# A change to a kernel

A Trainium2 kernel in raw Bass. Each change is traced through the code before it is run; then its result is given, and at the end why.

## The inputs

From the reference program:

~~~python
kernel_name = 'mk_vit_tower_postln_d4_tok_img768_r4_2fa9ba'
~~~

The reference program's inputs, by name, type and shape:

~~~text
x: float32 [64, 3, 96, 96]
L0_tok_W_proj: float32 [192, 768]
L0_tok_b_proj: float32 [192]
L0_attn_W_up: float32 [192, 576]
L0_attn_conv_w: float32 [288, 1, 4]
L0_attn_conv_b: float32 [288]
L0_attn_Wq: float32 [288, 288]
L0_attn_Wk: float32 [288, 288]
L0_attn_Wv: float32 [288, 288]
L0_attn_Wi: float32 [864, 8]
L0_attn_bi: float32 [8]
L0_attn_Wf: float32 [864, 8]
L0_attn_bf: float32 [8]
L0_attn_norm_w: float32 [288]
L0_attn_skip: float32 []
L0_attn_W_down: float32 [288, 192]
L0_ffn_w_in: float32 [1024, 192]
L0_ffn_g_in: float32 [192]
L0_ffn_w_out: float32 [192, 512]
L0_ffn_g_out: float32 [512]
L1_attn_w_qkv: float32 [576, 192]
L1_attn_b_qkv: float32 [576]
L1_attn_w_proj: float32 [192, 192]
L1_attn_b_proj: float32 [192]
L1_attn_projection: float32 [64, 16]
L1_ffn_ln1_g: float32 [192]
L1_ffn_ln1_b: float32 [192]
L1_ffn_qkv_w: float32 [192, 576]
L1_ffn_qkv_b: float32 [576]
L1_ffn_proj_w: float32 [192, 192]
L1_ffn_proj_b: float32 [192]
L1_ffn_ln2_g: float32 [192]
L1_ffn_ln2_b: float32 [192]
L1_ffn_gate_w: float32 [192, 8]
L1_ffn_w1: float32 [8, 192, 768]
L1_ffn_b1: float32 [8, 768]
L1_ffn_w2: float32 [8, 768, 192]
L1_ffn_b2: float32 [8, 192]
L2_attn_W_mem: float32 [192, 204]
L2_attn_conv_k: float32 [4, 1, 204]
L2_attn_W_q: float32 [192, 768]
L2_attn_theta_d_raw: float32 [1, 1, 12, 16, 4]
L2_attn_decay_slopes: float32 [12]
L2_attn_score_scale: float32 [12]
L2_attn_tanh_scale: float32 [12]
L2_attn_W_re: float32 [12, 16, 96]
L2_attn_W_im: float32 [12, 16, 96]
L2_attn_norm_scale: float32 [1, 1, 12, 16]
L2_attn_gate_W: float32 [192, 12]
L2_attn_gate_b: float32 [12]
L2_attn_skip_down_W: float32 [192, 48]
L2_attn_skip_up_W: float32 [48, 1152]
L2_attn_highway_scale: float32 [1, 1, 12, 1]
L2_attn_out_W: float32 [576, 192]
L2_ffn_gate_w: float32 [16, 192]
L2_ffn_shared_wg: float32 [2, 192, 768]
L2_ffn_shared_wu: float32 [2, 192, 768]
L2_ffn_shared_wd: float32 [2, 768, 192]
L2_ffn_wg: float32 [16, 192, 768]
L2_ffn_wu: float32 [16, 192, 768]
L2_ffn_wd: float32 [16, 768, 192]
L3_attn_w_in: float32 [576, 192]
L3_attn_w_out: float32 [192, 192]
L3_ffn_router_w: float32 [192, 8]
L3_ffn_wi: float32 [8, 192, 768]
L3_ffn_wo: float32 [8, 768, 192]
~~~

## The kernel

This version passes the check below. Parts that the changes do not touch are left out, as marked.

~~~python
from contextlib import ExitStack
import concourse.bass as bass
from concourse import mybir
F32 = mybir.dt.float32
BF16 = mybir.dt.bfloat16
ALU = mybir.AluOpType
ACT = mybir.ActivationFunctionType
AX = mybir.AxisListType.X
AXY = mybir.AxisListType.XY
D = 192
CH = 96
IMG = 36
T = 3 * IMG
NT = 22
G = 2
# ... lines 16 to 23 left out
FF = 512
ROUND = 12582912.0
class Lane:
# ... lines 27 to 29 left out
    def need(self, *sems):
        for s in sems:
# ... lines 32 to 44 left out
class Stage:
    def __init__(self, nc, name, cst):
        self.nc, self.name, self.ctx = nc, name, ExitStack()
        self.psum, self.bank, self.cst = cst.get("psum"), 0, cst
        self.own, self.before = [], cst.get("semaphores", [])
# ... lines 50 to 74 left out
    def sems(self, *names):
        return [self.sem(n) for n in names]
# ... lines 77 to 86 left out
        self.nc, self.ctx, self.cst = nc, ExitStack(), cst
# ... lines 88 to 103 left out
def credit(eng, *sems):
    for s in sems:
# ... lines 106 to 127 left out
class Norm:
    def __init__(self, S, h, hx):
# ... lines 130 to 134 left out
        self.done, self.var, self.root, self.inv = S.sems("n_done", "n_var", "n_root", "n_inv")
# ... lines 136 to 206 left out
def stage_tok(nc, A, h, cst):
    K = 768 // 128
    with Stage(nc, "tok", cst) as S:
# ... lines 210 to 212 left out
        py = S.ps([128, 4, 512])
        s_w, s_const, s_y, s_h = S.sems("w", "const", "y", "h")
        s_x = S.sems(*(f"x{p}" for p in range(NP)))
# ... lines 216 to 246 left out
def clear_rows(sp, cst):
    sp.dma_start(cst["xs"].rearrange("(a p) n -> p a n", p=128),
                 cst["zeros"][:].unsqueeze(1).broadcast_to([128, MAXB * BLOCK // 128, D])).then_inc(cst["clean"], 16)
# ... lines 250 to 262 left out
    wgx = S.sb("wgx", [CH + 1, 2, 128])
    wd = S.sb("wd", [CH, MC, D])
    cw = S.sb("cw", [CH, MC, 4])
    cb = S.sb("cb", [CH, MC])
    nw = S.sb("nw", [CH, MC])
    skip = S.sb("skip", [CH, 1])
    first0 = S.sb("first0", [NH, C])
    firstneg = S.sb("firstneg", [NH, C])
    left = S.sb("left", [128, C])
    right = S.sb("right", [128, G, 4, T])
    pick = S.sb("pick", [128, 4, T])
    bufs = (wup, wupT, wq, wk, wv, wqT, wkT, wvT, wgq, wgk, wgv, wgx, wd, cw, cb, nw, skip, first0, firstneg, left, right, pick)
    return bufs, [
        (wup[:], A["ml_wup"].rearrange("(k p) n -> p k n", p=CH)),
        (wv[:], A["ml_wv"].rearrange("(k p) n -> p k n", p=CH)),
        (wqT[:], A["ml_wqT"].rearrange("(k p) n -> p k n", p=128)),
        (wkT[:], A["ml_wkT"].rearrange("(k p) n -> p k n", p=128)),
        (wvT[:], A["ml_wvT"].rearrange("(k p) n -> p k n", p=CH)),
        (wgq[:], A["ml_wgq"].rearrange("(k p) n -> p k n", p=128)),
        (wgk[:], A["ml_wgk"].rearrange("(k p) n -> p k n", p=128)),
        (wgv[:], A["ml_wgv"].rearrange("(k p) n -> p k n", p=CH)),
        (wupT[:], A["ml_wupT"].rearrange("(k p) n -> p k n", p=CH)),
        (wgx[CH:CH + 1, 1], A["ml_bif"]),
        (wq[:], A["ml_wq"].rearrange("(k p) n -> p k n", p=CH)),
        (wk[:], A["ml_wk"].rearrange("(k p) n -> p k n", p=CH)),
        (wd[:], A["ml_wd"].rearrange("(k p) n -> p k n", p=CH)),
        (cw[:], A["ml_cw"].rearrange("(k p) n -> p k n", p=CH)),
        (cb[:], A["ml_cb"]), (nw[:], A["ml_nw"]),
        (skip[:], bcast(A["ml_skip"], CH)),
        (first0[:], A["first0"]), (firstneg[:], A["firstneg"]),
        (left[:], A["ml_left"]), (right[:].rearrange("p u j n -> p (u j n)"), A["ml_right"]),
        (pick[:].rearrange("p j n -> p (j n)"), A["ml_pick"])]
def stage_mlstm(nc, A, h, cst):
    NH, DH, INNER, MC = 8, 36, 288, 3
    QS = DH ** -0.5
    ident = cst["ident"]
    with Stage(nc, "ml", cst) as S:
        (wup, wupT, wq, wk, wv, wqT, wkT, wvT, wgq, wgk, wgv, wgx, wd, cw, cb, nw, skip, first0, firstneg,
         left, right, pick) = cst["ahead"]["ml"]
        wgm = S.sb("wgm", [CH, MC, 128])
        wmean = S.sb("wmean", [CH, MC * NH])
        hT = S.sb("hT", [CH + 1, 2, 2, C])
        xm = S.sb("xm", [CH, MC, C])
        zr = S.sb("zr", [CH, MC, C])
        xc = S.sb("xc", [CH, MC, C])
        xs = S.sb("xs", [CH, MC, C])
        sz = S.sb("sz", [CH, MC, C])
        scale = S.sb("scale", [CH, 2, MC, C])
        shift = S.sb("shift", [CH, 2, MC, C])
        vs = S.sb("vs", [T, 2, G, NH, DH + 1])
        qT = S.sb("qT", [128, 4, C])
        kT = S.sb("kT", [128, 4, C])
        gf = S.sb("gf", [NH, 6, C])
        gm = S.sb("gm", [128, C])
        thr = S.sb("thr", [T, G, NH])
        dd = S.sb("dd", [T, G, 2, 4 * T])
        cc = S.sb("cc", [T, G, 2, 4 * T])
        hn = S.sb("hn", [T, G, NH, DH])
        sq = S.sb("sq", [T, G, NH, DH])
        sm = S.sb("sm", [T, 6, G, NH])
        y = S.sb("y", [CH, MC, C])
        rest = Rest(S, h, ((0, 8), (8, 16), (16, NT)))
        bank = lambda b: S.psum[:, b, :]
        (s_w, s_fix, s_mean, s_wv, p_wg, c_wgm, p_wgx, s_gate, p_A, c_A, p_up, c_xm, c_z, c_conv, c_xs, c_sz, g_y,
         p_v, c_v, g_f, g_e, g_l, g_line, g_i, g_m, g_t, g_r, p_q, c_q, p_k, c_k, p_t, c_thr, p_d, c_e, p_s, c_c,
         p_o, n_sum, c_sq, n_line, n_var, n_ln, n_root, c_hn, p_hn, y_line, c_y, p_y, c_add) = S.sems(
            *("w fix mean wv p_wg c_wgm p_wgx gate p_A c_A p_up c_xm c_z c_conv c_xs c_sz g_y "
              "p_v c_v g_f g_e g_l g_line g_i g_m g_t g_r p_q c_q p_k c_k p_t c_thr p_d c_e p_s c_c "
              "p_o n_sum c_sq n_line n_var n_ln n_root c_hn p_hn y_line c_y p_y c_add").split())
        def cols(u):
            return slice(u * T, u * T + T)
        def pair(b, n, rows=CH):
            return bank(b)[0:rows, 0:n * C].rearrange("p (m n) -> p m n", n=C)
        def heads(b):
            return S.psum[0:T, b:b + G, 0:NH * 37].rearrange("p u (h n) -> p u h n", n=37)
        with nc.Block() as block:
            @block.sync
            def _(sp):
                S.arrived(sp, s_w)
                S.clear_before(sp)
                clear_rows(sp, cst)
            @block.gpsimd
            def _(pool):
                def products(p):
                    pool.wait_ge(c_xs, MC * (p + 1))
                    pool.wait_ge(c_sz, p + 1)
                    if p:
                        pool.wait_ge(g_r, p)
                    if p >= 2:
                        pool.wait_ge(c_y, p - 1)
                    pool.tensor_tensor(scale[:, p % 2], sz[:], nw[:].unsqueeze(2).broadcast_to([CH, MC, C]), ALU.mult)
                    F.then(pool.tensor_scalar(shift[:, p % 2], xs[:], skip[:, 0:1], None, ALU.mult))
                    pool.tensor_tensor(shift[:, p % 2], shift[:, p % 2], sz[:], ALU.mult).then_inc(g_y, 1)
                def spread_peaks(p):
                    pool.wait_ge(g_y, p + 1)
                    pool.wait_ge(g_m, 2 * p + 2)
                    for a in range(2):
                        r = slice(64 * a, 64 * a + NH)
                        ins = pool.tensor_tensor(right[r], gm[r, :].rearrange("p (u n) -> p u n", u=G).unsqueeze(2).broadcast_to([NH, G, 4, T]),
                                                 pick[r].unsqueeze(1).broadcast_to([NH, G, 4, T]), ALU.mult)
                    ins.then_inc(g_r, 1)
                F = Chain(pool, s_fix)
                F.then(pool.memset(hT[CH:CH + 1], 1.0))
                F.then(pool.memset(vs[:], 1.0))
                F.then(pool.memset(wgx[0:CH], 0.0))
                for p in range(NP):
                    products(p)
                    spread_peaks(p)
            @block.tensor
            def _(pe):
                def turn(p):
                    if p:
                        pe.wait_ge(c_v, p)
                    for k in range(2):
                        for u in range(G):
                            o = k * C + u * T
                            ins = pe.transpose(bank(0)[0:CH, o:o + T], h[:, 2 * p + u, k * CH:(k + 1) * CH], ident[0:T, 0:T])
                    ins.then_inc(p_A, 1)
                def up(p):
                    pe.wait_ge(c_A, p + 1)
                    if p:
                        pe.wait_ge(c_v, p)
                    for m in range(2 * MC):
                        if p and m == 4:
                            pe.wait_ge(c_q, 2 * p - 1)
                            pe.wait_ge(g_i, p)
                        o = m % 2 * C
                        for k in range(2):
                            ins = pe.matmul(bank((0, 1, 4)[m // 2])[0:CH, o:o + C], wup[:, k, m * CH:(m + 1) * CH], hT[0:CH, p % 2, k, :],
                                            start=(k == 0), stop=(k == 1))
                        if m % 2:
                            ins.then_inc(p_up, 1)
                def values(p):
                    pe.wait_ge(c_xm, 2 * p + 2)
                    pe.wait_ge(c_z, 2 * p + 1)
                    for u in range(G):
                        if p:
                            pe.wait_ge(c_e, 4 * (p - 1) + u + 1)
                        for k in range(MC):
                            ins = pe.matmul(bank(u)[0:T, 0:INNER], xm[:, k, cols(u)], wv[:, k, :], start=(k == 0), stop=(k == MC - 1))
                    ins.then_inc(p_v, 1)
                def project(p, w, b0, done, gate):
                    for m in range(4):
                        o = m % 2 * C
                        for k in range(MC):
                            pe.wait_ge(c_xs, MC * p + k + 1)
                            ins = pe.matmul(bank(b0 + m // 2)[:, o:o + C], w[:, k, m * 128:(m + 1) * 128], xs[:, k, :],
                                            start=(k == 0), stop=(k == MC - 1 and not (gate and m == 0)))
                        if gate and m == 0:
                            for k in range(2):
                                n = CH + k
                                ins = pe.matmul(bank(b0)[:, 0:C], wgx[0:n, k, :], hT[0:n, p % 2, k, :], start=False, stop=(k == 1))
                        if m % 2:
                            ins.then_inc(done, 1)
                def queries(p):
                    if p:
                        pe.wait_ge(c_e, 4 * p)
                    project(p, wq, 4, p_q, True)
                def keys(p):
                    if p:
                        pe.wait_ge(c_c, 4 * p)
# ... lines 424 to 690 left out
                    here = h[:, 2 * p:2 * p + 2, :]
                    dve.tensor_tensor(here, here, bank(5)[0:T, 0:G * D].rearrange("p (u n) -> p u n", u=G), ALU.add).then_inc(c_add, 1)
                    dve.wait_ge(c_add, p + 1)
                    for u in range(G):
                        rest.look(dve, 2 * p + u)
                Y = Chain(dve, y_line)
                dve.wait_ge(s_w, 1)
                per = wv[:].rearrange("p k (h n) -> p (k h) n", n=DH)
                W = Chain(dve, s_mean)
                W.then(dve.tensor_reduce(wmean[:], per, AX, ALU.add))
                W.then(dve.tensor_scalar(wmean[:], wmean[:], 1.0 / DH, None, ALU.mult))
                dve.tensor_tensor(per, per, wmean[:].unsqueeze(2).broadcast_to([CH, MC * NH, DH]), ALU.subtract).then_inc(s_wv, 1)
                conv(0)
                dve.wait_ge(p_wg, 1)
                dve.tensor_copy(wgm[:].rearrange("p m n -> p (m n)"), bank(3)[0:CH, 0:MC * 128]).then_inc(c_wgm, 1)
                mixed = bank(2)[0:CH, 0:MC * 128].rearrange("p (m n) -> p m n", n=128)
                for e in range(2):
                    dve.tensor_copy(wq[:, :, 64 * e:64 * e + NH], mixed[:, :, 64 * e:64 * e + NH])
                dve.wait_ge(s_fix, 3)
                values(0)
                dve.wait_ge(p_wgx, 1)
                dve.tensor_copy(wgx[0:CH].rearrange("p k n -> p (k n)"), bank(5)[0:CH, 0:2 * 128]).then_inc(s_gate, 1)
                forget(0)
                decay(0)
                keys(0)
                conv(1)
                for p in range(NP):
                    more = p + 1 < NP
                    weigh(p)
                    if more:
                        values(p + 1)
                    variances(p)
                    if more:
                        forget(p + 1)
                    normalise(p)
                    if more:
                        decay(p + 1)
                        keys(p + 1)
                    gated(p)
                    if p + 2 < NP:
                        conv(p + 2)
                    add(p)
                    if p in (4, 8):
                        rest.gather(dve, (p - 4) // 4)
                    if p in (6, 10):
                        rest.apply(dve, (p - 6) // 4)
                rest.gather(dve, 2)
                rest.apply(dve, 2)
def weights_bitffn(S, A):
    w1 = S.sb("w1", [CH, 2, 2 * FF])
    w2 = S.sb("w2", [128, 4, D])
    gi = S.sb("gi", [T, D])
    go = S.sb("go", [T, FF])
    return (w1, w2, gi, go), [
        (w1[:], A["bf_w1"].rearrange("(k p) n -> p k n", p=CH)), (w2[:], A["bf_w2"].rearrange("(k p) n -> p k n", p=128)),
        (gi[:], bcast(A["bf_gi"], T)), (go[:], bcast(A["bf_go"], T))]
def stage_bitffn(nc, A, h, cst):
    TOP = 127.0 / 1e-5
    ident, side, half = cst["ident"], cst["side"], cst["half"]
    with Stage(nc, "bf", cst) as S:
        w1, w2, gi, go = cst["ahead"]["bf"]
        w1b = S.sb("w1b", [CH, 2, 2 * FF], BF16)
        w2b = S.sb("w2b", [128, 4, D], BF16)
        ones = S.sb("ones", [128, 128])
        rnd = S.sb("rnd", [128, 2])
        wsum = S.sb("wsum", [128, 2])
        wsc = S.sb("wsc", [128, 4])
        xT = S.sb("xT", [CH, 2, 2, C], BF16)
        sg = S.sb("sg", [T, G, FF])
        y = S.sb("y", [T, 2, G, FF])
        pg = S.sb("pg", [T, 3, G, FF])
        yT = S.sb("yT", [128, G, 4, T], BF16)
        sq = S.sb("sq", [T, 2, FF])
        hq = S.sb("hq", [T, 2, D])
        col = S.sb("col", [T, 2, 8, NT])
        SUM, PEAK, RSTD, RW, STEP, INV, SCALE, DEQ = range(8)
        groups = ((0, 4), (4, 12), (12, NT))
        rest = Rest(S, h, ((0, 8), (8, 16), (16, NT)))
        bank = lambda b: S.psum[:, b, :]
        (s_w, s_fix, s_line, w_abs, w_sum, a_w, w_ready, v_in, g_in, a_si, g_ri, v_qi, g_di, g_line, a_xs, p_xT, c_xT, p_H,
         a_sg, v_y, a_sq, g_p, g_rm, v_qm, g_dm, a_ys, p_yT, c_yT0, c_yT1, p_out, v_add) = S.sems(
            *("w fix line w_abs w_sum a_w w_ready v_in g_in a_si g_ri v_qi g_di g_line a_xs p_xT c_xT p_H "
              "a_sg v_y a_sq g_p g_rm v_qm g_dm a_ys p_yT c_yT0 c_yT1 p_out v_add").split())
        c_yT = (c_yT0, c_yT1)
        def first(i, a, b):
            return col[:, 0, i, a:b]
        def second(i, a, b):
            return col[:, 1, i, a:b]
        def group_of(t):
            return [a <= t < b for a, b in groups].index(True)
        with nc.Block() as block:
            @block.sync
            def _(sp):
                S.arrived(sp, s_w)
                S.clear_before(sp)
                S.load_ahead(sp)
            @block.gpsimd
            def _(pool):
                L = Chain(pool, g_line)
                def spreads(of, a, b, j, width):
                    L.then(pool.tensor_scalar(of(RSTD, a, b), of(SUM, a, b), 1.0 / width, 1e-6, ALU.mult, ALU.add))
                    L.then(pool.tensor_tensor(of(RSTD, a, b), of(RSTD, a, b), half[0:T, 0:b - a], ALU.pow))
                    return pool.tensor_scalar(of(RW, a, b), of(RSTD, a, b), wsc[0:T, j:j + 1], None, ALU.mult)
                def scaled(of, a, b):
                    return pool.tensor_tensor(of(DEQ, a, b), of(INV, a, b), of(RW, a, b), ALU.mult)
                def inputs(g):
                    a, b = groups[g]
                    pool.tensor_tensor(side[:, a:b, :], h[:, a:b, :], gi[:].unsqueeze(1).broadcast_to([T, b - a, D]),
                                       ALU.mult).then_inc(g_in, 1)
                def inputs_scaled(g):
                    a, b = groups[g]
                    pool.wait_ge(a_si, b)
                    spreads(first, a, b, 0, D).then_inc(g_ri, 1)
                def inputs_back(g):
                    a, b = groups[g]
                    pool.wait_ge(v_qi, g + 1)
                    scaled(first, a, b).then_inc(g_di, 1)
                def products(t):
                    p, u = t // G, t % G
                    pool.wait_ge(v_y, t + 1)
                    if p >= 3:
                        pool.wait_ge(p_yT, t - 5)
                    pool.tensor_tensor(pg[:, p % 3, u], y[:, p % 2, u], go[:], ALU.mult).then_inc(g_p, 1)
                def level(g, a, b):
                    pool.wait_ge(rest.root, g + 1)
                    for t in range(a, b):
                        rest.level(pool, t)
                pool.memset(ones[:], 1.0).then_inc(s_fix, 1)
                pool.memset(rnd[:, 0:1], ROUND).then_inc(s_fix, 1)
                pool.memset(rnd[:, 1:2], -ROUND).then_inc(s_fix, 1)
                pool.wait_ge(s_w, 1)
                inputs(1)
                pool.wait_ge(w_ready, 1)
                for g in range(2):
                    inputs_scaled(g)
                for g in range(2):
                    inputs_back(g)
                for p in range(NP + 2):
                    if 1 <= p <= NP:
                        pool.wait_ge(v_qm, p)
                        scaled(second, 2 * p - 2, 2 * p).then_inc(g_dm, 1)
                    if p < NP:
                        products(2 * p)
                        products(2 * p + 1)
                        pool.wait_ge(a_sq, 2 * p + 2)
                        spreads(second, 2 * p, 2 * p + 2, 1, FF).then_inc(g_rm, 1)
                    if p == 0:
                        inputs(2)
                    if p == 1:
                        inputs_scaled(2)
                    if p == 2:
                        inputs_back(2)
                    if p == 7:
                        rest.power(pool, 0)
                        level(0, 0, 8)
                    if p == NP:
                        rest.power(pool, 1)
                        level(1, 8, 16)
                rest.power(pool, 2)
                level(2, 16, 19)
            @block.tensor
            def _(pe):
                def turn(p):
                    pe.wait_ge(a_xs, G * p + 2)
                    if p:
                        pe.wait_ge(c_xT, p)
                    for c in range(2):
                        for u in range(G):
                            o = c * C + u * T
                            ins = pe.transpose(bank(6)[0:CH, o:o + T], side[:, G * p + u, c * CH:(c + 1) * CH], ident[0:T, 0:T])
                    ins.then_inc(p_xT, 1)
                def hidden(t):
                    p, u = t // G, t % G
                    pe.wait_ge(c_xT, p + 1)
                    if t >= 2:
                        pe.wait_ge(v_y, t - 1)
                    for part in (1, 0):
                        for c in range(2):
                            ins = pe.matmul(bank(2 * u + part)[0:T, :], xT[:, p % 2, c, u * T:u * T + T],
                                            w1b[:, c, part * FF:(part + 1) * FF], start=(c == 0), stop=(c == 1))
                    ins.then_inc(p_H, 1)
                def turn_y(t):
                    p, u = t // G, t % G
                    pe.wait_ge(a_ys, t + 1)
                    if p:
                        pe.wait_ge(c_yT[u], p)
                    for m in range(4):
                        ins = pe.transpose(bank(4 + u)[:, m * T:m * T + T], pg[:, p % 3, u, m * 128:(m + 1) * 128], ident[0:T, 0:T])
                    ins.then_inc(p_yT, 1)
                def output(t):
                    p, u = t // G, t % G
                    pe.wait_ge(c_yT[u], p + 1)
                    if p:
                        pe.wait_ge(v_add, 2 * p)
                    for m in range(4):
                        ins = pe.matmul(bank(7)[0:T, u * D:u * D + D], yT[:, u, m, :], w2b[:, m, :], start=(m == 0), stop=(m == 3))
                    ins.then_inc(p_out, 1)
                pe.wait_ge(s_fix, 3)
                pe.wait_ge(w_abs, 1)
                pe.matmul(bank(7)[:, 0:1], ones[0:CH, :], wsum[0:CH, 0:1], start=True, stop=True)
                pe.matmul(bank(7)[:, 1:2], ones[:], wsum[:, 1:2], start=True, stop=True).then_inc(w_sum, 1)
                turn(0)
                pe.wait_ge(w_ready, 1)
                for p in range(NP + 2):
                    if p < NP:
                        hidden(2 * p)
                    if p >= 2:
                        turn_y(2 * p - 4)
                    if p < NP:
                        hidden(2 * p + 1)
                    if p >= 2:
                        turn_y(2 * p - 3)
                    if p + 1 < NP:
                        turn(p + 1)
                    if p >= 2:
                        output(2 * p - 4)
                        output(2 * p - 3)
            @block.scalar
            def _(act):
                def squares(g):
                    a, b = groups[g]
                    for t in range(a, b):
                        if t >= 2:
                            act.wait_ge(a_si, t - 1)
# ... lines 915 to 927 left out
                def gated(t):
                    u = t % G
                    act.wait_ge(p_H, t + 1)
                    act.wait_ge(g_di, group_of(t) + 1)
                    if t >= 2:
                        act.wait_ge(v_y, t - 1)
                    act.activation(sg[:, u], bank(2 * u + 1)[0:T, :], ACT.Silu, scale=first(DEQ, t, t + 1)).then_inc(a_sg, 1)
                def power(t):
                    act.wait_ge(v_y, t + 1)
                    if t >= 2:
                        act.wait_ge(a_sq, t - 1)
                    act.activation(sq[:, t % 2], y[:, t // G % 2, t % G], ACT.Square, accum_out=second(SUM, t, t + 1)).then_inc(a_sq, 1)
                def requantised(t):
                    p, u = t // G, t % G
                    act.wait_ge(v_qm, p + 1)
                    act.activation(pg[:, p % 3, u], pg[:, p % 3, u], ACT.Identity, bias=rnd[0:T, 0:1],
                                   scale=second(SCALE, t, t + 1)).then_inc(a_ys, 1)
                def turned_y(t):
                    p = t // G
                    act.wait_ge(p_yT, t + 1)
                    if p:
                        act.wait_ge(p_out, t - 1)
                    act.activation(yT[:, 0].rearrange("p m n -> p (m n)"), bank(4)[:, 0:4 * T], ACT.Identity,
                                   bias=rnd[:, 1:2]).then_inc(c_yT[0], 1)
                act.preload_act_table_set("silu_and_others")
                squares(0)
                act.wait_ge(s_w, 1)
                act.wait_ge(s_fix, 3)
                squares(1)
                act.wait_ge(w_sum, 2)
                act.activation(w1[:], w1[:], ACT.Identity, bias=rnd[0:CH, 0:1], scale=wsc[0:CH, 2:3]).then_inc(a_w, 1)
                act.activation(w2[:], w2[:], ACT.Identity, bias=rnd[:, 0:1], scale=wsc[:, 3:4]).then_inc(a_w, 1)
                quantised(0)
                turned(0)
                quantised(1)
                for p in range(NP + 2):
                    if 1 <= p <= NP:
                        requantised(2 * p - 2)
                        requantised(2 * p - 1)
                    if p < NP:
                        gated(2 * p)
                    if p >= 2:
                        turned_y(2 * p - 4)
                    if p < NP:
                        power(2 * p)
                        gated(2 * p + 1)
                    if p + 1 < NP:
                        turned(p + 1)
                    if p < NP:
                        power(2 * p + 1)
                    if p == 0:
                        squares(2)
                    if p + 2 < NP:
                        quantised(p + 2)
            @block.vector
            def _(dve):
                L = Chain(dve, s_line)
                def steps(of, a, b):
                    L.then(dve.tensor_scalar(of(STEP, a, b), of(PEAK, a, b), 1.0 / 127, 1e-30, ALU.mult, ALU.max))
                    L.then(dve.reciprocal(of(INV, a, b), of(STEP, a, b)))
                def scales(of, a, b):
                    L.then(dve.scalar_tensor_tensor(of(SCALE, a, b), of(RSTD, a, b), TOP, of(INV, a, b), ALU.mult, ALU.min))
                    return dve.reciprocal(of(INV, a, b), of(SCALE, a, b))
                def inputs(g):
                    a, b = groups[g]
                    if g == 0:
                        dve.tensor_tensor(side[:, a:b, :], h[:, a:b, :], gi[:].unsqueeze(1).broadcast_to([T, b - a, D]),
                                          ALU.mult).then_inc(v_in, 1)
                        dve.wait_ge(v_in, 1)
                    else:
                        dve.wait_ge(g_in, g)
                    L.then(dve.tensor_reduce(first(PEAK, a, b), side[:, a:b, :], AX, ALU.max, apply_absolute_value=True))
                    steps(first, a, b)
                def inputs_scaled(g):
                    a, b = groups[g]
                    dve.wait_ge(g_ri, g + 1)
                    scales(first, a, b).then_inc(v_qi, 1)
                def gated(t):
                    p, u = t // G, t % G
                    dve.wait_ge(a_sg, t + 1)
                    if p >= 2:
                        dve.wait_ge(a_sq, t - 3)
                        dve.wait_ge(g_p, t - 3)
                    dve.scalar_tensor_tensor(y[:, p % 2, u], bank(2 * u)[0:T, :], first(DEQ, t, t + 1), sg[:, u], ALU.mult,
                                             ALU.mult).then_inc(v_y, 1)
                def peaks(p):
                    a, b = 2 * p, 2 * p + 2
                    dve.wait_ge(g_p, b)
                    L.then(dve.tensor_reduce(second(PEAK, a, b), pg[:, p % 3], AX, ALU.max, apply_absolute_value=True))
                    steps(second, a, b)
                    dve.wait_ge(g_rm, p + 1)
                    scales(second, a, b).then_inc(v_qm, 1)
                def turned_y(t):
                    p = t // G
                    dve.wait_ge(p_yT, t + 1)
                    if p:
                        dve.wait_ge(p_out, t - 1)
                    dve.tensor_scalar(yT[:, 1].rearrange("p m n -> p (m n)"), bank(5)[:, 0:4 * T], ROUND, None,
                                      ALU.subtract).then_inc(c_yT[1], 1)
                def add(p):
                    dve.wait_ge(p_out, 2 * p + 2)
                    dve.wait_ge(g_dm, p + 1)
                    for t in (2 * p, 2 * p + 1):
                        dve.scalar_tensor_tensor(h[:, t, :], bank(7)[0:T, t % G * D:t % G * D + D], second(DEQ, t, t + 1), h[:, t, :],
                                                 ALU.mult, ALU.add).then_inc(v_add, 1)
                    for t in (2 * p, 2 * p + 1):
                        dve.wait_ge(v_add, t + 1)
                        rest.look(dve, t)
                dve.wait_ge(s_w, 1)
                dve.tensor_reduce(wsum[0:CH, 0:1], w1[:].rearrange("p k n -> p (k n)"), AX, ALU.add, apply_absolute_value=True)
                L.then(dve.tensor_reduce(wsum[:, 1:2], w2[:].rearrange("p k n -> p (k n)"), AX, ALU.add, apply_absolute_value=True))
                dve.sem_inc(w_abs, 1)
                inputs(0)
                dve.wait_ge(w_sum, 1)
                for j, size in enumerate((2 * FF * D, FF * D)):
                    L.then(dve.tensor_scalar(wsc[:, j:j + 1], bank(7)[:, j:j + 1], 1.0 / size, 1e-5, ALU.mult, ALU.max))
                L.then(dve.reciprocal(wsc[:, 2:4], wsc[:, 0:2]))
                dve.sem_inc(w_sum, 1)
                inputs(1)
                for j, (w, wb) in enumerate(((w1, w1b), (w2, w2b))):
                    dve.wait_ge(a_w, j + 1)
                    L.then(dve.tensor_scalar(w[:], w[:], ROUND, 1.0, ALU.subtract, ALU.min))
                    L.then(dve.tensor_scalar(wb[:], w[:], -1.0, None, ALU.max))
                dve.sem_inc(w_ready, 1)
                inputs_scaled(0)
                inputs_scaled(1)
                for p in range(NP + 3):
                    if p >= 3:
                        add(p - 3)
                    if p == 6:
                        rest.gather(dve, 0)
                    if p == 10:
                        rest.gather(dve, 1)
                    if 1 <= p <= NP:
                        peaks(p - 1)
                    if p < NP:
                        gated(2 * p)
                    if 2 <= p <= NP + 1:
                        turned_y(2 * p - 3)
                    if p < NP:
                        gated(2 * p + 1)
                    if p == 1:
                        inputs(2)
                    if p == 2:
                        inputs_scaled(2)
                rest.gather(dve, 2)
                dve.wait_ge(rest.root, 3)
                for t in range(19, NT):
                    rest.level(dve, t)
def weights_performer(S, A):
    wqk = S.sb("wqk", [CH + 1, 2, 2 * D])
    wv = S.sb("wv", [CH + 1, 2, D])
    wo = S.sb("wo", [CH + 1, 2, D])
    proj = S.sb("proj", [CH, 128])
    bufs = (wqk, wv, wo, proj)
    return bufs, [
        (wqk[0:CH], A["pf_wqk"].rearrange("(k p) n -> p k n", p=CH)), (wqk[CH:CH + 1, 1], A["pf_bqk"]),
        (wv[0:CH], A["pf_wv"].rearrange("(k p) n -> p k n", p=CH)), (wv[CH:CH + 1, 1], A["pf_bv"]),
        (wo[0:CH], A["pf_wo"].rearrange("(k p) n -> p k n", p=CH)), (wo[CH:CH + 1, 1], A["pf_bo"]),
        (proj[:], A["pf_proj"])]
class Rest:
    def __init__(self, S, h, groups):
        self.h, self.groups, self.K = h, groups, None
        self.st = S.sb("rst", [T, NT, 6])
        self.mv = S.sb("rmv", [T, NT, 2])
        self.vt = S.sb("rvt", [T, 2, NT])
        self.var_out, self.r, self.half = S.cst["hvar"], S.cst["hr"], S.cst["half"]
        self.seen, self.var, self.root, self.line = S.sems("r_seen", "r_var", "r_root", "r_line")
    def look(self, dve, t):
        dve.bn_stats(self.st[:, t, :], self.h[:, t, :]).then_inc(self.seen, 1)
    def gather(self, dve, g):
        a, b = self.groups[g]
        if self.K is None:
            self.K = Chain(dve, self.line)
        dve.wait_ge(self.seen, b)
        for t in range(a, b):
            ins = dve.bn_aggr(self.mv[:, t, :], self.st[:, t, :])
        self.K.then(ins)
        dve.tensor_scalar(self.vt[:, 0, a:b], self.mv[:, a:b, 1], LN_EPS, None, ALU.add).then_inc(self.var, 1)
        dve.tensor_copy(self.var_out[:, a:b], self.mv[:, a:b, 1])
    def power(self, pool, g):
        a, b = self.groups[g]
        pool.wait_ge(self.var, g + 1)
        pool.tensor_tensor(self.r[:, a:b], self.vt[:, 0, a:b], self.half[0:T, 0:b - a], ALU.pow).then_inc(self.root, 1)
    def level(self, eng, t):
        eng.tensor_scalar(self.h[:, t, :], self.h[:, t, :], self.mv[:, t, 0:1], self.r[:, t:t + 1], ALU.subtract, ALU.mult)
    def scalar(self, act, g):
        a, b = self.groups[g]
        act.wait_ge(self.var, g + 1)
        act.activation(self.r[:, a:b], self.vt[:, 0, a:b], ACT.Sqrt).then_inc(self.root, 1)
    def apply(self, dve, g):
        a, b = self.groups[g]
        r, v, tmp = self.r[:, a:b], self.vt[:, 0, a:b], self.vt[:, 1, a:b]
        dve.wait_ge(self.root, g + 1)
        self.K.then(dve.reciprocal(r, r))
        polish(dve, self.K.then, r, v, tmp)
        for t in range(a, b):
            dve.tensor_scalar(self.h[:, t, :], self.h[:, t, :], self.mv[:, t, 0:1], self.r[:, t:t + 1], ALU.subtract, ALU.mult)
def stage_performer(nc, A, h, cst):
    NH, DH, GR, M = 12, 16, 3, 64
    ident, same = cst["ident"], cst["same"]
    with Stage(nc, "pf", cst) as S:
        (wqk, wv, wo, proj) = cst["ahead"]["pf"]
        hT = S.sb("hT", [CH + 1, 2, 2, C])
        q = S.sb("q", [CH, 2, C])
        k_ = S.sb("k", [CH, 2, C])
        fq = S.sb("fq", [128, 2, GR, 2, C])
        fk = S.sb("fk", [128, 2, GR, 2, C])
        vz = S.sb("vz", [T, 2, G, 6, 2, 32])
        half = S.sb("half", [T, 2, 32])
        aa = S.sb("aa", [T, 2, 4, GR, T])
        rd = S.sb("rd", [CH, 2, 2 * T])
        oT = S.sb("oT", [CH + 1, 2, 2, C])
        rest = Rest(S, h, ((0, 8), (8, 16), (16, NT)))
        bank = lambda b: S.psum[:, b, :]
        PO, BX, BY = 5, 6, 7
        (s_w, s_fix, s_half, p_A, c_A, p_q, c_q, p_k, c_k, p_v, c_v, p_fq, c_fq, p_fk, c_rl, c_fk, p_a, c_a,
         p_o, c_rd, c_o, p_y, c_y) = S.sems(
            *"w fix half p_A c_A p_q c_q p_k c_k p_v c_v p_fq c_fq p_fk c_rl c_fk p_a c_a p_o c_rd c_o p_y c_y".split())
        def cols(u):
            return slice(u * T, u * T + T)
        with nc.Block() as block:
# ... lines 1150 to 1161 left out
            def _(pe):
# ... lines 1163 to 1210 left out
                def products(t):
                    p, u = t // G, t % G
                    pe.wait_ge(c_fq, GR * (p + 1))
                    pe.wait_ge(c_fk, GR * (p + 1))
                    if t:
                        pe.wait_ge(c_a, 4 * t)
                    for m in range(2):
                        for j in range(GR):
                            for e in range(2):
                                r = slice(64 * e, 64 * e + 64)
                                ins = pe.matmul(bank(2 * m + e)[0:T, j * T:j * T + T], fk[r, p % 2, j, m, cols(u)],
                                                fq[r, p % 2, j, m, cols(u)], start=(j == 0), stop=True, skip_group_check=True)
                        ins.then_inc(p_a, 1)
# ... lines 1224 to 1259 left out
                for p in range(NP):
# ... lines 1261 to 1263 left out
                    products(2 * p)
                    if more:
                        queries(p + 1)
                    products(2 * p + 1)
# ... lines 1268 to 1385 left out
class Moments:
    def __init__(self, S, name, src, mv):
# ... lines 1388 to 1390 left out
        self.seen, self.var, self.root, self.ready = S.sems(*(f"{name}_{n}" for n in ("seen", "var", "root", "ready")))
# ... lines 1392 to 1432 left out
def stage_attention(nc, A, h, cst):
    NH, DH, GR = 12, 16, 3
    ident, smask, side = cst["ident"], cst["smask"], cst["side"]
    with Stage(nc, "at", cst) as S:
# ... lines 1437 to 1451 left out
        after = Moments(S, "after", side, cst["mv"])
        bank = lambda b: S.psum[:, b, :]
        SC, TR, PO, BX, BY = (0, 1, 2), (3, 4), 5, 6, 7
        (s_w, s_fix, s_ready, s_line, s_var, s_root, s_r2, s_xn, p_A, c_A, p_q, c_q, p_k, c_k, p_v, c_v, p_s, c_mx, c_sub, c_e,
         p_t, c_t, p_o, c_rd, c_o, p_y, c_y) = S.sems(
            *"w fix ready line var root r2 xn p_A c_A p_q c_q p_k c_k p_v c_v p_s c_mx c_sub c_e p_t c_t p_o c_rd c_o p_y c_y".split())
# ... lines 1458 to 1722 left out
def make_route(kind):
    E, TOP = {"gelu": (8, 2), "swiglu": (16, 2), "relu": (8, 1)}[kind]
    def stage_route(nc, A, h, cst):
        ident, side, mv, picks, gates, xT = [cst[k] for k in ("ident", "side", "mv", "picks", "gates", "xT")]
        gelu = kind == "gelu"
        with Stage(nc, "rt_" + kind, cst) as S:
# ... lines 1729 to 1747 left out
            (s_w, s_hx, s_done, c_xn, p_T, c_T, c_xT, p_l, v, c_d, c_e, c_g, p_g, c_gT, p_b, c_b) = S.sems(
                *"w hx done c_xn p_T c_T c_xT p_l v c_d c_e c_g p_g c_gT p_b c_b".split())
            s_dve = S.sems("dve0", "dve1")
# ... lines 1751 to 1889 left out
def make_dispatch(kind):
    E, TOP = {"gelu": (8, 2), "swiglu": (16, 2), "relu": (8, 1)}[kind]
    NB = block_count(kind)
    def stage_dispatch(nc, A, h, cst):
        picks, slots, owner = cst["picks"], cst["slots"], cst["owner"]
        rows = cst["side"] if kind == "gelu" else h
        with Stage(nc, "dp_" + kind, cst) as S:
            iota = S.sb("iota", [T, 16])
            before = S.sb("before", [T, T])
# ... lines 1899 to 1909 left out
            s_w, v, c_m, p_m, c_slot = S.sems("w", "v", "c_m", "p_m", "c_slot")
# ... lines 1911 to 1967 left out
def make_combine(kind):
    TOP, NB = {"gelu": 2, "swiglu": 2, "relu": 1}[kind], block_count(kind)
    def stage_combine(nc, A, h, cst):
        slots, gates = cst["slots"], cst["gates"]
        with Stage(nc, "cb_" + kind, cst) as S:
# ... lines 1973 to 1975 left out
            s_add, s_shared = S.sems("add", "shared")
# ... lines 1977 to 2019 left out
def make_blocks(kind):
# ... lines 2021 to 2032 left out
    def stage_blocks(nc, A, h, cst):
        ident, owner = cst["ident"], cst["owner"]
        w2all = cst["ahead"]["w2" + kind]
        with Stage(nc, "bl_" + kind, cst) as S:
# ... lines 2037 to 2046 left out
            s_w = S.sems(*(f"w1{i}" for i in range(DEEP)))
            s_x = S.sems(*(f"x{i}" for i in range(DEEP)))
            s_st = S.sems("st0", "st1")
            s_all, s_w2, p_T, c_T, s_up, s_silu, s_hid, s_dn, c_y = S.sems(*"all w2 p_T c_T up silu hid dn c_y".split())
# ... lines 2051 to 2193 left out
def stage_shared(nc, A, h, cst):
# ... lines 2195 to 2197 left out
    with Stage(nc, "shared", cst) as S:
# ... lines 2199 to 2204 left out
        s_w = S.sems("w0", "w1")
        s_up, s_silu, s_hid, s_dn, s_acc = S.sems("up", "silu", "hid", "dn", "acc")
# ... lines 2207 to 2324 left out
def stage_spectral(nc, A, h, cst):
# ... lines 2326 to 2331 left out
    with Stage(nc, "sp", cst) as S:
# ... lines 2333 to 2356 left out
        (s_w, s_fix, s_line, s_wj, s_exp, a_exp, s_theta, p_A, c_A, g_s, p_z, c_z, z_line, c_th, c_lp, c_pw, c_tanh, p_x, c_x,
         p_q, c_q, g_phi, g_kw, v_kv, c_abs, c_sin, c_cos, v_cx, p_cs, c_mul, c_cs, g_add, f_line, v_ov, p_oT, c_oT,
         p_yg, c_sg, p_yv, c_yv, p_y, c_y) = S.sems(
            *("w fix line wj exp a_exp theta p_A c_A g_s p_z c_z z_line c_th c_lp c_pw c_tanh p_x c_x "
              "p_q c_q g_phi g_kw v_kv c_abs c_sin c_cos v_cx p_cs c_mul c_cs g_add f_line v_ov p_oT c_oT "
              "p_yg c_sg p_yv c_yv p_y c_y").split())
# ... lines 2363 to 2368 left out
        with nc.Block() as block:
# ... lines 2370 to 2612 left out
            def _(dve):
# ... lines 2614 to 2640 left out
                def products(p, u):
                    dve.wait_ge(p_cs, G * p + u + 1)
                    dve.wait_ge(c_q, G * p + u + 1)
                    if p:
                        dve.wait_ge(v_ov, p)
                    re, im = banks(4 * u), banks(4 * u + 2)
                    q = lambda r: qs[:, u, r].unsqueeze(1).broadcast_to([T, 2, HF])
                    dve.tensor_scalar(den[:, u], bank(4 * u)[0:T, HF:HF + NH], 1e-4, None, ALU.max)
                    for part, (x, y) in enumerate(((re, im), (im, re))):
                        dve.tensor_tensor(halves(pr[:, u, part, 0]), x, q(0), ALU.mult)
                        dve.tensor_tensor(halves(pr[:, u, part, 1]), y, q(1), ALU.mult).then_inc(c_mul, 1)
# ... lines 2652 to 2719 left out
                for p in range(NP):
                    more = p + 1 < NP
                    products(p, 0)
                    products(p, 1)
# ... lines 2724 to 2749 left out
def stage_quantised(nc, A, h, cst):
# ... lines 2751 to 2754 left out
    with Stage(nc, "qa", cst) as S:
# ... lines 2756 to 2787 left out
        (s_w, s_fix, s_line, s_max, s_gp, s_ready, s_tm, p_A, c_A, p_q, c_q, p_k, c_k, p_v, c_v, a_z, c_z, g_line, g_v, p_s, c_s,
         c_int, v_mx, g_sub, c_exp, v_sum, v_rp, p_vb, c_vb0, c_vb1, g_p0, g_p1, a_r, p_t, c_t0, c_t1, p_o, c_o, a_h, g_h,
         a_c, c_cT, p_y, c_y, a_y, v_y, g_r, s_st, a_root, a_n, a_q, g_q, p_T, v_h, v_nr) = S.sems(
            *("w fix line max gp ready tm p_A c_A p_q c_q p_k c_k p_v c_v a_z c_z g_line g_v p_s c_s "
              "c_int v_mx g_sub c_exp v_sum v_rp p_vb c_vb0 c_vb1 g_p0 g_p1 a_r p_t c_t0 c_t1 p_o c_o a_h g_h "
              "a_c c_cT p_y c_y a_y v_y g_r st a_root a_n a_q g_q p_T v_h v_nr").split())
        c_vb, g_p, c_t = (c_vb0, c_vb1), (g_p0, g_p1), (c_t0, c_t1)
# ... lines 2795 to 2809 left out
        with nc.Block() as block:
# ... lines 2811 to 2815 left out
            def _(pool):
# ... lines 2817 to 2837 left out
                for p in range(NP):
                    e = E[:, G * p + 1].rearrange("p i j n -> p (i j) n")
                    pool.tensor_tensor(e, e, wide(rp[:, p, NH:2 * NH], NH), ALU.mult).then_inc(g_p[1], 1)
# ... lines 2841 to 2846 left out
                for p in range(NP):
                    pool.wait_ge(v_y, p + 1)
# ... lines 2849 to 2854 left out
            def _(pe):
# ... lines 2856 to 2905 left out
                def turn_p(t):
# ... lines 2907 to 2909 left out
                    else:
                        pe.wait_ge(g_p[0], p + 1)
# ... lines 2912 to 2976 left out
            def _(act):
# ... lines 2978 to 2999 left out
                def lifted(p):
                    act.wait_ge(g_p[1], p + 1)
# ... lines 3002 to 3073 left out
            def _(dve):
# ... lines 3075 to 3125 left out
                def shares(p):
                    e = E[:, G * p].rearrange("p i j n -> p (i j) n")
                    dve.tensor_tensor(e, e, wide(rp[:, p, 0:NH], NH), ALU.mult).then_inc(g_p[0], 1)
# ... lines 3129 to 3139 left out
                def fixed(p):
                    dve.wait_ge(a_y, p + 1)
                    dve.tensor_scalar(yf[:, :, pair(p)], yf[:, :, pair(p)], ROUND, sc[0:CH, Y_:Y_ + 1], ALU.subtract,
                                      ALU.mult).then_inc(v_y, 1)
# ... lines 3144 to 3311 left out
def tower(nc, A, out, h_in=None):
    cst = {}
    with Stage(nc, "tower", cst) as S:
# ... lines 3315 to 3330 left out
        s_c, s_z, s_out = S.sems("const", "zeros", "out")
# ... lines 3332 to 3334 left out
        cst["got"] = S.sems(*(f"got{i}" for i in range(WAY)))
        cst["semaphores"] = []
        cst["consts"] = [(cst[k][:], A[k]) for k in loaded]
        with nc.Block() as block:
# ... lines 3339 to 3343 left out
            def _(sp):
                if h_in is not None:
                    sp.wait_ge(s_z, 1)
                    clear_rows(sp, cst)
# ... lines 3348 to 3514 left out
~~~

## The check

Each version is built for the chip and then run in the instruction-level simulator with its race detector on. The run must end, and the outputs must be finite and agree with the reference within bounds. A version can fail by a data race, a semaphore race, a deadlock, NaN or inf, wrong values, a read of memory that it has not written, or a refusal by the build. The simulator fills memory that was never written with NaN and refuses most reads of bytes that still belong to an earlier tile.

## Change 1, to the kernel above

~~~diff
--- before.py
+++ after.py
@@ -340,7 +340,6 @@
             def _(sp):
                 S.arrived(sp, s_w)
                 S.clear_before(sp)
-                clear_rows(sp, cst)
             @block.gpsimd
             def _(pool):
                 def products(p):
~~~

### Trace

1. The diff has one hunk, in the `@block.sync` body of `stage_mlstm`. It deletes `clear_rows(sp, cst)` after `S.arrived(sp, s_w)` and `S.clear_before(sp)`. Touched through the helper: DRAM buffer `cst["xs"]`, source tile `cst["zeros"]`, semaphore `cst["clean"]`. No SBUF tile, PSUM bank, shape or index of the mLSTM stage changes.

2. What the removed call does. `clear_rows` issues `sp.dma_start(cst["xs"].rearrange("(a p) n -> p a n", p=128), cst["zeros"][:]...broadcast_to([128, MAXB * BLOCK // 128, D])).then_inc(cst["clean"], 16)`. One call writes zeros into all MAXB * BLOCK rows of the shared row buffer and raises `clean` by 16. The call itself contains no wait, so no wait leaves with it. What leaves is one full write of `cst["xs"]` and one step 0 -> 16 of `clean`.

3. Name check: is the local `xs = S.sb("xs", [CH, MC, C])` in this stage the thing cleared? No. The helper uses `cst["xs"]`, whose rearrange has D columns and 128-row groups, while the local `xs` is an SBUF tile read by `project` and `products`. Its counting by `c_xs` (`pool.wait_ge(c_xs, MC * (p + 1))`, from 3 at p=0 up to 3*NP at the last pair) does not involve the removed DMA. The mLSTM arithmetic is unaffected.

4. Does another wait inside the mLSTM stage depend on the sync queue past this point? Loads are handled by `S.arrived(sp, s_w)`, which stays, and `dve.wait_ge(s_w, 1)` has its source there. `s_fix` reaches its 3 from three pool memsets. Nothing printed in the stage names `clean`. So this stage still ends.

5. Who else performs the clear? The printed calls are this one and the one in `tower`, whose guard is `if h_in is not None: sp.wait_ge(s_z, 1); clear_rows(sp, cst)`. The signature is `def tower(nc, A, out, h_in=None)`. With the default, as in a run that starts from the image inputs through `stage_tok`, that branch emits nothing. In the printed lines a full run therefore has exactly one clear, the deleted one. The guarded call reads as a substitute for runs that enter part-way with a given `h_in`.

6. Could an unprinted clear remain, in `stage_tok` or a later stage? The printed sync body of `stage_bitffn` holds only `arrived`, `clear_before` and `load_ahead`. Bodies of tok, performer, attention and the route stages are left out, so this is not excluded by sight. No printed line shows one.

7. Who needs the zeros? `make_dispatch` takes `rows`, `picks`, `slots`, `owner` and places token rows into expert blocks; `make_blocks` loads block rows into slots counted by `s_x`. Blocks padded beyond the tokens of an expert need defined rows, which is the purpose of the clear. The first dispatch must follow the clear, since a scatter racing the zero fill would lose rows. The Trainium skill on DMA says queues and engines do not order two DMAs; only waiting for the full completion count does. A passing kernel under a race detector therefore likely has some consumer waiting for `clean`, whose only visible producer increments by 16. The exact waiting line is in the left-out part of dispatch or blocks.

8. Value by hand, full run: before, `clean` is 0, then 16 when the fill issued in mLSTM lands, and the wait ahead of the first write of `cst["xs"]` passes. After, `clean` stays 0 through mLSTM, BitFFN, performer and on to the first dispatch. A wait for 16 (or any positive count) is never met; the waiting queue stops, and the engines that depend on the dispatched rows stop behind it.

9. Alternative: if nothing waited on `clean`, padded rows of `cst["xs"]` would be read as never-written NaN. That outcome comes only after the dispatch and is reached only if the wait does not exist. With the wait in place, the stall comes first.

10. Weighing: the mLSTM stage itself is sound; the fault is the loss of the sole visible producer of `clean` and of the zeros. A missing increment stalls on every schedule and ahead of the uninitialised read. The forecast is a hang at the first dispatch that waits for the cleared rows; the residual doubt is the unprinted waiting line and possible other calls.

Verdict before the run: it deadlocks (chance of passing: 4 in 100).

### Result

The version deadlocked.

~~~text
DeadlockException: Deadlock detected!
simulate(): machine quiescent with 5 timeline(s) still parked — deadlock:
  The program has branches, so an instruction said to be still to come may never run.
  Core 0: PL is stuck at I-11224 (RegisterMove, just before kernel.py:1886): tower_clean (Sem103) is 0 and must be >= 16. Nothing found on this core adds to it.
  Core 0: PE is stuck at I-11363 (EventSemaphore, just before kernel.py:2095): barrier_Pool_Activation_PE_DVE_SP_release (Sem97) is 0 and must be >= 1. PL I-11370 (EventSemaphore, just before kernel.py:2084) would add 4, but comes 91 instructions after I-11224, where PL is stuck; 14 more instructions would add to it.
  Core 0: DVE is stuck at I-11365 (EventSemaphore, just before kernel.py:2168): barrier_Pool_Activation_PE_DVE_SP_release (Sem97) is 0 and must be >= 1. PL I-11370 (EventSemaphore, just before kernel.py:2084) would add 4, but comes 91 instructions after I-11224, where PL is stuck; 14 more instructions would add to it.
  Core 0: SP is stuck at I-11367 (EventSemaphore, just before kernel.py:74): barrier_Pool_Activation_PE_DVE_SP_release (Sem97) is 0 and must be >= 1. PL I-11370 (EventSemaphore, just before kernel.py:2084) would add 4, but comes 91 instructions after I-11224, where PL is stuck; 14 more instructions would add to it.
  ... the rest is left out
~~~

## Trying a fix

Step 8 found it: PL's line, I-11224, has `tower_clean` at 0 where 16 is needed, and no producer. PE, DVE and SP wait behind PL for the barrier release; the fifth timeline is cut. `stage_bitffn`, likely next, can supply the fill without restoring it to mLSTM.

~~~diff
--- before.py
+++ after.py
@@ -783,4 +783,5 @@
                 S.arrived(sp, s_w)
                 S.clear_before(sp)
+                clear_rows(sp, cst)
                 S.load_ahead(sp)
             @block.gpsimd
~~~

One call again writes the zero rows and raises `clean` from 0 to 16, so the Pool wait is met. The fill touches none of BitFFN's tiles or semaphores, and `clear_rows` adds no wait. The risk is stage order, which is not printed: BitFFN must come before the first dispatch, and `cst["zeros"]` must still be intact. The definition order makes both likely. Chance of passing: 92 in 100.

The patched version passed the check.

The run confirms that one call in `stage_bitffn` supplies the increment and the zeros in time; the patched version was not run on a chip. It cures the fault and keeps the fill out of mLSTM. The place was a guess at the stage order. The fill is now issued ahead of `S.load_ahead(sp)`. The guarded call in `tower` is another place to mend, untested.

## Why change 1 failed

A wait for a count that no instruction adds never ends: that rule comes from the code and the message. Before the change, the unconditional `clear_rows(sp, cst)` in mLSTM protected the later wait. A chip would be harmed as well; the Trainium skill's page on debugging hangs names unsatisfiable semaphore waits as a cause of hangs. Not run on a chip.

The trace in hindsight. The forecast was right. Steps 5, 7 and 8 decided it: one unguarded printed call, a `clean` that goes from 0 to 16 only through it, and a consumer that waits for it. Step 7 inferred the wait, as it says, from left-out lines; the message settles that it exists, asks for 16 and stands on PL. Step 6 left open an unprinted clear, and "Nothing found on this core adds to it" closes that doubt. Step 9's NaN reading is not reached. Step 8 lists "BitFFN, performer and on" as passed before the stall, but the printed lines do not show the order of stages; that was a guess. The pass of the patched version agrees with it for BitFFN, since a clear issued there still meets the wait. Step 7 also places the waiting line in the left-out part of dispatch or blocks. The message puts PL just before kernel.py:1886, in left-out lines before `def make_dispatch`, which may belong to the route stage or to a helper that dispatch calls. The place of the wait therefore stays open, and the forecast of a hang does not rest on it.

To carry over. When a removed call carries a `then_inc`, list every other producer of that semaphore, with the guard on each, and look for waits on it in every stage, since the stage that loses the line may not use it at all.
